# A change to a kernel

A Trainium2 kernel in Tile. Each change is traced through the code before it is run; then its result is given, and at the end why.

## The inputs

The reference program's inputs, by name, type and shape:

~~~text
x: float32 [8, 128, 36, 36]
L0_conv_c0: float32 [1, 128, 1, 1]
L0_conv_w_x: float32 [128, 128, 1, 1]
L0_conv_b_x: float32 [128]
L0_conv_w_qx: float32 [128, 128, 3, 3]
L0_conv_w_qc: float32 [128, 128, 3, 3]
L0_conv_w_kx: float32 [128, 128, 3, 3]
L0_conv_w_kc: float32 [128, 128, 3, 3]
L0_conv_w_vx: float32 [128, 128, 3, 3]
L0_conv_w_vc: float32 [128, 128, 3, 3]
L0_conv_w_z: float32 [128, 256, 1, 1]
L0_conv_b_z: float32 [128]
L0_conv_w_n: float32 [128, 256, 1, 1]
L0_conv_b_n: float32 [128]
L0_conv_w_h: float32 [128, 384, 1, 1]
L0_conv_b_h: float32 [128]
L0_conv_w_o: float32 [128, 128, 1, 1]
L0_conv_b_o: float32 [128]
L1_attn_mask: bool [4, 512]
L1_attn_Wq: float32 [128, 128]
L1_attn_bq: float32 [128]
L1_attn_Wk: float32 [128, 128]
L1_attn_bk: float32 [128]
L1_attn_w: float32 [128]
L1_attn_bw: float32 [1]
L1_ffn_gate_w: float32 [64, 128]
L1_ffn_gate_b: float32 [64]
L1_ffn_weight1: float32 [64, 129, 512]
L1_ffn_weight2: float32 [64, 513, 128]
~~~

## The kernel

This version passes the check below. Parts that the changes do not touch are left out, as marked.

~~~python
from collections import deque
from contextlib import ExitStack
import concourse.bass as bass
import concourse.tile as tile
from concourse import mybir
from concourse.masks import make_identity
from concourse._compat import with_exitstack
F32 = mybir.dt.float32
AF = mybir.ActivationFunctionType
ALU = mybir.AluOpType
AX = mybir.AxisListType
NB, C, H, W = 8, 128, 36, 36
N = H * W
HV, WV = H - 2, W - 2
HW = W // 2
D = HV * WV
CH = 432
NCH = N // CH
RC = H // NCH
T = 108
NT = N // T
TPC = CH // T
KT = [(j, min(128, N - j)) for j in range(0, N, 128)]
NKT = len(KT)
REM = KT[-1][1]
DT = 116
DTILES = [(o, min(DT, D - o)) for o in range(0, D, DT)]
NDT = len(DTILES)
KROWS = [(0, 12), (12, 11), (23, 11)]
G = 32
E, HID, O = 64, 512, 128
NHC = HID // 128
EG = 4
NGR = E // EG
NF = 8
FIVES = 4 * 5 * (NF // 2)
SLOTS = []
# ... lines 38 to 42 left out
NP = len(SLOTS)
IN_TURN = [m + i for m in range(NF // 2) for i in (0, NF // 2)]
LAG = 3
SHIFT = 6.5
DVE_PAIRS = (1, 4, 7, 10)
TURNS = (2, 5, 8, 11)
NEXT_AT = {k: IN_TURN[i : i + 2] for k, i in zip(TURNS, (1, 3, 5, 7))}
PACE = 400
HALVES = [slice(0, 64), slice(64, 128)]
REM_BANKS = [[(q + i, rows) for i in range(2) for rows in HALVES] for q in (0, 2)]
REM_BANKS.append([(NF // 2 + i, slice(0, 128)) for i in range(4)])
REM_SLOTS = [REM_BANKS[:2], REM_BANKS[2:]]
# ... lines 55 to 83 left out
):
# ... lines 85 to 87 left out
    const = ctx.enter_context(tc.tile_pool(name="const", bufs=1))
    small = ctx.enter_context(tc.tile_pool(name="small", bufs=3))
    dram = ctx.enter_context(
        tc.tile_pool(name="dram", bufs=1, space=bass.MemoryType.DRAM)
    )
    def loaded(ap, name, pool=const, tag=None):
        t = pool.tile(list(ap.shape), F32, tag=tag or name, name=name)
        nc.sync.dma_start(t, ap)
        return t
    kd = [dram.tile([NKT, 128, NF * 128], F32, tag=f"kd{b % 2}", name=f"kd{b}") for b in range(NB)]
    tokd = [dram.tile([N, C], F32, tag=f"tokd{b % 2}", name=f"tokd{b}") for b in range(NB)]
    t2d = [dram.tile([C, N], F32, tag=f"t2d{b}", name=f"t2d{b}") for b in range(NB)]
    gd = [dram.tile([E, N], F32, tag=f"gd{b}", name=f"gd{b}") for b in range(NB)]
    pooled_s = const.tile([128, E * NB + 32 - NB], F32, tag="pooled", name="pooled")
    nc.gpsimd.memset(pooled_s[:, E * NB :], 0.0)
    pooled = pooled_s[:, : E * NB].rearrange("p (e b) -> p e b", b=NB)
    ident = const.tile([128, 128], F32, tag="ident", name="ident")
    make_identity(nc, ident)
    with ExitStack() as loop, ExitStack() as score:
        def pool(name, bufs, stack=loop, side="left", space=bass.MemoryType.SB):
            return stack.enter_context(
                tc.tile_pool(name=name, bufs=bufs, side=side, space=space)
            )
# ... lines 111 to 123 left out
        def big_tile(name):
            return big.tile([128, NT * 128], F32, tag="big", name=name)
        def chunk_tile(name):
            return chunks.tile([128, CH], F32, tag="chunk", name=name)
        def aux(name):
            return ps_n.tile([128, 512], F32, tag="n", name=name)
        xs = {}
        def load_x(b):
            xs[b] = big_tile(f"x{b}")
            nc.sync.dma_start(xs[b][:, :N], x[b])
        raw_taps, turned_taps = {}, {}
        def load_raw_taps(w, name):
            h = big_tile(name)[:, : 12 * C].rearrange("p (y j c) -> p y j c", y=3, j=4)
            g = w.rearrange("i (y x) o -> i y x o", x=3)
            g1 = chunk_tile("g1")[:, : 3 * C].rearrange("p (y c) -> p y c", y=3)
            nc.sync.dma_start(h[:, :, 0, :], g[:, :, 0, :])
            nc.sync.dma_start(h[:, :, 3, :], g[:, :, 2, :])
            nc.sync.dma_start(g1, g[:, :, 1, :])
            raw_taps[name] = (h, g1)
# ... lines 143 to 157 left out
        bw_s = const.tile([128, 1], F32, tag="bw", name="bw_s")
# ... lines 159 to 161 left out
        eps = const.tile([128, 1], F32, tag="eps", name="eps")
        nc.gpsimd.memset(eps, 1e-5)
        ones = const.tile([128, 128], F32, tag="ones", name="ones")
        nc.gpsimd.memset(ones, 1.0)
        gavg = const.tile([C, C], F32, tag="gavg", name="gavg")
# ... lines 167 to 176 left out
        pairs = const.tile([128, 2, 2], F32, tag="pairs", name="pairs")
# ... lines 178 to 182 left out
        by_key = const.tile([128, 2, REM], F32, tag="by_key", name="by_key")
# ... lines 184 to 187 left out
        xpad = one.tile([C, H + 2, W + 2], F32, tag="xpad", name="xpad")
        nc.gpsimd.memset(xpad, 0.0)
        xwin = one.tile([C, 4, (H + 2) * HW], F32, tag="xwin", name="xwin")
        for r in (0, H + 1):
            nc.gpsimd.memset(xwin[:, :, r * HW : (r + 1) * HW], 0.0)
        hb = const.tile([C, 1], F32, tag="hb", name="hb")
        def context():
# ... lines 195 to 201 left out
            vc = small.tile([C, 1], F32, tag="vc", name="vc")
# ... lines 203 to 208 left out
        LNEXP = "natural_log_exp_and_others"
        nc.scalar.preload_act_table_set(LNEXP)
        def rsqrt(dst, var):
            nc.scalar.activation(dst, var, AF.Ln, bias=eps[: var.shape[0]])
            nc.scalar.activation(dst, dst, AF.Exp, scale=-0.5)
        TAKE = (False, 0)
        def step(rest=1):
            return (False, rest)
        def matmuls(rest=0):
            return (True, rest)
        behind = [0]
        def bmm(out, lhsT, rhs, **kw):
            behind[0] += max(out.free_size(), 128) + 20
            mm(out, lhsT, rhs, **kw)
        def turned_to(out, in_, identity):
            behind[0] += 148
            nc.tensor.transpose(out, in_, identity)
        def conv_turns(taps, rows, y0, dst, inner):
# ... lines 227 to 229 left out
            for j in range(4):
# ... lines 231 to 237 left out
                for (t0, cols), used in ((even, j < 3), (odd, j > 0)):
                    if used:
                        d = dst[:, :, cols]
                        m = ps[:, :, t0 : t0 + d.shape[-1]]
                        if j == 0 or (j == 1 and cols is odd[1]):
                            nc.vector.tensor_copy(d, m)
                        elif j == 2 and cols is odd[1]:
                            nc.vector.tensor_sub(d, d, m)
                        else:
                            nc.vector.tensor_add(d, m, d)
                yield matmuls()
        def turn_taps(name, eng):
            h, g1 = raw_taps[name]
            half = chunk_tile("half")[:, : 3 * C].rearrange("p (y c) -> p y c", y=3)
            eng.tensor_add(half, h[:, :, 0, :], h[:, :, 3, :])
            eng.tensor_scalar(half, half, 0.5, None, ALU.mult)
            eng.tensor_scalar(g1, g1, 0.5, None, ALU.mult)
            eng.tensor_add(h[:, :, 1, :], half, g1)
            eng.tensor_sub(h[:, :, 2, :], half, g1)
            turned_taps[name] = dram.tile([C, 12 * C], F32, tag=name, name=f"{name}_d")
            nc.sync.dma_start(turned_taps[name], h.rearrange("p y j c -> p (y j c)"))
        def load_taps(name):
            if name in raw_taps:
                return raw_taps.pop(name)[0]
            t = big_tile(name)[:, : 12 * C]
            nc.sync.dma_start(t, turned_taps[name])
            return t.rearrange("p (y j c) -> p y j c", y=3, j=4)
        taps = {}
        def normal(b):
# ... lines 267 to 272 left out
            st = small.tile([C, NCH, 6], F32, tag="gn_st", name="gn_st")
# ... lines 274 to 276 left out
            mv = small.tile([C, 2], F32, tag="gn_mv", name="gn_mv")
# ... lines 278 to 282 left out
            gm = small.tile([C, 1], F32, tag="gm", name="gm")
            nc.vector.tensor_copy(gm, pm[:, :1])
            dev = small.tile([C, 1], F32, tag="dev", name="dev")
# ... lines 286 to 293 left out
            rs = small.tile([C, 1], F32, tag="gn_rs", name="gn_rs")
# ... lines 295 to 304 left out
            bxn = small.tile([C, 1], F32, tag="bxn", name="bxn")
# ... lines 306 to 326 left out
        def grid(t, width):
            return t.rearrange("p (a b) -> p a b", b=width)
        def conv_keys(b):
            k = convolved["k"] = big_tile("k0")
            if b == 0:
                taps["k"] = load_taps("wk_t")
            for r0, nr in KROWS:
                yield from conv_turns(
                    taps["k"], (r0, nr), 1, grid(k[:, r0 * WV : (r0 + nr) * WV], WV), True
                )
        def tanh_parts(h):
            def exp():
                nc.scalar.activation(h, h, AF.Exp, scale=2.0)
            def log():
                nc.scalar.activation(h, h, AF.Ln, bias=ones[:, 0:1])
            def share():
                nc.scalar.activation(h, h, AF.Exp, scale=-1.0)
                nc.gpsimd.tensor_scalar(h, h, -2.0, 1.0, ALU.mult, ALU.add)
            return exp, log, share
        def layer0(b):
            r = xs[b][:, :N]
# ... lines 348 to 378 left out
            for c in range(NCH):
                cols = slice(c * CH, (c + 1) * CH)
                q = chunk_tile("q0")
                for says in conv_turns(wq_t, (c * RC, RC), 0, grid(q, W), False):
                    yield says
                    if late and says == TAKE:
                        late.popleft()()
                yield matmuls(1)
# ... lines 387 to 389 left out
                def total(j):
                    n = DTILES[j][1]
                    of = ex[0] if j == 1 else tot
                    nc.gpsimd.tensor_add(tot[:n], of[:n], ex[j][:n])
# ... lines 394 to 434 left out
                nc.vector.tensor_add(px[:, :CH], px[:, :CH], ax)
                nc.vector.tensor_scalar(hp[:, cols], px[:, :CH], hb, 15.0, ALU.add, ALU.min)
                if b == 0:
                    first_chunk_done(c, hp)
# ... lines 439 to 441 left out
            if b == 0:
                return
            while late:
                yield step(1)
# ... lines 446 to 457 left out
        def signs():
            sign = big_tile("sign")[:, : NF * 128]
            nc.gpsimd.memset(sign, 0.0)
            for n, first, half in ((5, 0, sign[:, : NF * 64]), (6, FIVES, sign[:, NF * 64 :])):
                groups = NF * 64 >> n
                for r in range(n):
                    v = half.rearrange("p (g h b l) -> p g h b l", g=groups, b=2, l=2**r)
                    for bit, value in ((0, -1.0), (1, 1.0)):
# ... lines 466 to 470 left out
                        )
            return sign
        feat = {}
        def features(sign):
            for name, wt_s in zip(("a_q", "a_k"), w_in):
# ... lines 476 to 481 left out
                a = const.tile([C, NF * 128], F32, tag=name, name=name)
# ... lines 483 to 488 left out
            wb = small.tile([128, 2], F32, tag="wb", name="wb")
# ... lines 490 to 497 left out
            cs_s = const.tile([128, NF], F32, tag="cs", name="cs_s")
            fb_s = const.tile([128, NF], F32, tag="fb", name="fb_s")
# ... lines 500 to 502 left out
            absw = small.tile([128, 1], F32, tag="absw", name="absw")
            nc.vector.tensor_scalar(absw, w1_s, -1.0, None, ALU.mult)
            nc.vector.tensor_tensor(absw, absw, w1_s, ALU.max)
            yield
            psw = aux("psw")
            mm(psw[:, :1], ones, absw, start=True, stop=True)
            yield
            eb_s = const.tile([128, 1], F32, tag="eb", name="eb_s")
# ... lines 511 to 513 left out
        def tokens(b):
            r = xs.pop(b)
            tok = big_tile("tok")[:, : NKT * C].rearrange("p (t c) -> p t c", c=C)
            st = small.tile([128, NKT, 6], F32, tag="ln_st", name="ln_st")
            mv = small.tile([128, NKT, 2], F32, tag="ln_mv", name="ln_mv")
            nc.gpsimd.memset(mv, 1.0)
            yield matmuls(2)
            for g in range(0, NKT, 4):
                tp = aux("tpl")
                some = list(range(g, min(g + 4, NKT)))
                for t in some:
                    o, n = KT[t]
# ... lines 526 to 550 left out
            rs = small.tile([128, NKT], F32, tag="ln_rs", name="ln_rs")
# ... lines 552 to 555 left out
            for g in range(0, NKT, 2):
                tp = aux("tpn")
                some = list(range(g, min(g + 2, NKT)))
                for t in some:
                    o, n = KT[t]
# ... lines 561 to 572 left out
            for g in range(0, NKT, 4):
                tp = aux("tpc")
                some = list(range(g, min(g + 4, NKT)))
                for t in some:
                    o, n = KT[t]
# ... lines 578 to 584 left out
            xr = two.tile([128, C + 1], F32, tag="xr", name="xr")
# ... lines 586 to 588 left out
        def first_tokens(c, hp):
            r = xs[0][:, :N]
            if c == 0:
                xh = big_tile("xh")[:, : NKT * (C + 1)].rearrange("p (t c) -> p t c", c=C + 1)
                nc.gpsimd.memset(xh[:, :, C : C + 1], 1.0)
                xr = two.tile([128, C + 1], F32, tag="xr", name="xr")
# ... lines 595 to 608 left out
            for some in ([(0, 1, 2)], [(3, 4, 5)], [(6, 7, 8), (9, 10)])[c]:
# ... lines 610 to 615 left out
                st = small.tile([128, 3, 6], F32, tag="ln_st", name="ln_st")
                mv = small.tile([128, 3, 2], F32, tag="ln_mv", name="ln_mv")
# ... lines 618 to 637 left out
                rs = small.tile([128, 3], F32, tag="ln_rs", name="ln_rs")[:, : len(some)]
# ... lines 639 to 659 left out
        def keys(b, tiles):
            xT = prepared[b][1]
            yield matmuls(1)
            for t in tiles:
                o, n = KT[t]
                first = (b, t) == (0, order[0])
                if first:
                    kf_of[0] = kfp.tile([128, NF, 128], F32, tag="kf", name="kf")
                for q0 in (0, NF // 2):
                    some = slice(q0, q0 + NF // 2)
                    pk = aux("pk1").rearrange("p (q t) -> p q t", t=128)
                    for q in range(NF // 2):
                        bmm(pk[:, q, :n], feat["a_k"][:, (q0 + q) * 128 : (q0 + q + 1) * 128],
                           xT[:, o : o + n], start=True, stop=True)
                    yield TAKE
                    if first:
                        ks = kf_of[0][:, some, :]
                    else:
                        ks = kstp.tile([128, NF // 2, 128], F32, tag="ks", name="ks")
                    nc.scalar.activation(ks[:, :, :n], pk[:, :, :n], AF.Exp)
                    kd3 = kd[b][t].rearrange("p (q t) -> p q t", t=128)[:, some, :]
                    if n == REM:
                        for x in range(2):
                            nc.gpsimd.tensor_scalar(
                                ks[:, :, (x + 1) * n : (x + 2) * n], ks[:, :, :n],
                                pairs[:, min(q0, 1), x : x + 1], None, ALU.mult,
                            )
                        nc.sync.dma_start(kd3[:, :, : 2 * n], ks[:, :, n : 3 * n])
                    else:
                        nc.sync.dma_start(kd3, ks)
                    if q0 > 0:
                        made.add((b, t))
                    yield matmuls()
        def query_block(b, c, q, qf):
            xT = prepared[b][1]
            pq = aux("pq1")
            bmm(pq[:, :CH], feat["a_q"][:, q * 128 : (q + 1) * 128], xT[:, c * CH : (c + 1) * CH],
               start=True, stop=True)
            yield TAKE
            nc.scalar.activation(qf[:, 0, :], pq[:, :CH], AF.Exp, bias=feat["fb_s"][:, q : q + 1])
            nc.gpsimd.tensor_scalar(
                qf[:, 1, :], qf[:, 0, :], feat["cs_s"][:, q : q + 1], None, ALU.mult
            )
            yield matmuls()
# ... lines 704 to 720 left out
        def weigh(pa, i, some, es, xh, xr):
            for j in some:
                if j < NKT - 1:
                    e, v = es[j][:, i * T : (i + 1) * T], xh[:, j, :]
                else:
                    rows = slice(32 * i, 32 * i + REM)
                    e, v = es[j][rows, :T], xr[rows]
                bmm(pa, e, v, start=(j == some[0]), stop=(j == some[-1]))
        def attend(b, c, es):
            xh, _, xr = prepared[b]
            if c == 0:
                t2 = big_tile("t2").rearrange("p (t c) -> p t c", c=128)
                mv = two.tile([T, NT, 2], F32, tag="t2_mv", name="t2_mv")
# ... lines 734 to 738 left out
            for i, at in enumerate(own):
                if i in early:
                    parts, sums = (order[NKT - 2 :],), early[i]
                else:
                    parts = (range(6), range(6, NKT))
                    sums = two.tile([T, C + 1], F32, tag="sums", name="sums")
# ... lines 745 to 752 left out
                inv = small.tile([T, 1], F32, tag="inv", name="inv")
# ... lines 754 to 757 left out
                st = small.tile([T, 6], F32, tag="t2_st", name="t2_st")
# ... lines 759 to 765 left out
        def gating(b):
            yield from gate_logits(b, range(NCH))
            yield from gate_tokens(b)
        logits = {}
        def gate_logits(b, chunks):
            t2, mv = attended[b]
            if b not in logits:
                logits[b] = (
                    big_tile("probs")[:E],
                    small.tile([E, NCH], F32, tag="mx", name="mx"),
# ... lines 776 to 779 left out
            rs = small.tile([T, len(tiles)], F32, tag="t2_rs", name="t2_rs")
            rsqrt(rs, mv[:, tiles[0] : tiles[-1] + 1, 1])
            yield matmuls()
            def turned(c, name):
                tp = aux("tp2")
                for j in range(TPC):
                    turned_to(tp[:, j * T : (j + 1) * T], t2[:T, c * TPC + j, :], ident[:T, :T])
                return tp, chunk_tile(name)
            at_end = b == NB - 1 and chunks[-1] == NCH - 1
            for c in chunks:
                tp, tt = turned(c, "t2T")
                yield TAKE
                if at_end:
                    for t in tiles:
                        nc.vector.tensor_scalar(
                            t2[:T, t, :], t2[:T, t, :], mv[:, t, 0:1],
                            rs[:, t - tiles[0] : t - tiles[0] + 1], ALU.subtract, ALU.mult,
                        )
                nc.vector.tensor_copy(tt, tp[:, :CH])
                nc.sync.dma_start(t2d[b][:, c * CH : (c + 1) * CH], tt)
                yield matmuls(1)
                for j0 in () if at_end else range(0, TPC, 2):
                    tp = aux("tp3")
                    for j in (j0, j0 + 1):
                        turned_to(tp[:T, j * C : (j + 1) * C], tt[:, j * T : (j + 1) * T], ident)
                    yield TAKE
                    behind[0] += 500
                    for j in (j0, j0 + 1):
                        t = c * TPC + j
                        nc.vector.tensor_scalar(
                            t2[:T, t, :], tp[:T, j * C : (j + 1) * C],
                            mv[:, t, 0:1], rs[:, t - tiles[0] : t - tiles[0] + 1],
                            ALU.subtract, ALU.mult,
                        )
                    yield matmuls()
            for c in chunks:
                tp, xc = turned(c, "xc")
                yield TAKE
                nc.vector.tensor_copy(xc, tp[:, :CH])
                yield matmuls(2)
                pg = aux("pg")
                bmm(pg[:E, :CH], gw_s, xc, start=True, stop=True)
                yield TAKE
                nc.vector.tensor_scalar(
                    pr[:, c * CH : (c + 1) * CH], pg[:E, :CH], gb_s, None, ALU.add, ALU.max,
                    accum_out=mx[:, c : c + 1],
                )
                if b == NB - 1:
                    nc.vector.max(
                        out=pr[:, N + 8 * c : N + 8 * c + 8], in_=pr[:, c * CH : (c + 1) * CH]
                    )
                yield matmuls()
        def keep_awake(n):
            ps = aux("idle")
            for i in range(n):
                mm(ps, ones, feat["a_k"][:, :512], start=True, stop=True)
        def gate_tokens(b):
            t2, _ = attended.pop(b)
            scores, mx = logits.pop(b)
            pr = scores[:, :N]
            nm = small.tile([E, 1], F32, tag="nm", name="nm")
            yield step()
            nc.vector.tensor_reduce(nm, mx, AX.X, ALU.max, negate=True)
            yield step(2)
            top = small.tile([E, 8], F32, tag="top", name="top")
            inv = small.tile([E, 1], F32, tag="ginv", name="ginv")
            if b == NB - 1:
                each = chunk_tile("each")[:E, :E]
            tot = small.tile([E, NCH], F32, tag="tot", name="tot")
            gt = big_tile("gt")[:E, :N]
            if b == NB - 1:
                keep_awake(6)
                nc.vector.max(out=top, in_=scores[:, N : N + 8 * NCH])
                nc.vector.match_replace(out=gt, in_to_replace=top, in_values=pr, imm_value=-1e30)
                all_of = big_tile("all")[:E, :N]
                nc.scalar.activation(all_of, pr, AF.Exp, bias=nm, accum_out=tot[:, 0:1])
                nc.vector.reciprocal(inv, tot[:, 0:1])
                nc.vector.tensor_scalar(each, ident[:E, :E], inv, None, ALU.mult)
                for g in range(2):
                    cols = slice(g * N // 2, (g + 1) * N // 2)
                    nc.scalar.activation(gt[:, cols], gt[:, cols], AF.Exp, bias=nm)
                    nc.vector.tensor_sub(gt[:, cols], all_of[:, cols], gt[:, cols])
                nc.scalar.activation(all_of, gt, AF.Copy, scale=inv)
            else:
                parts = [slice(c * CH, (c + 1) * CH) for c in range(NCH)]
                tops = gt[:, : NCH * 8].rearrange("p (c k) -> p c k", k=8)
                for c, cols in enumerate(parts):
                    nc.scalar.activation(
                        pr[:, cols], pr[:, cols], AF.Exp, bias=nm, accum_out=tot[:, c : c + 1]
                    )
                    yield step()
                yield step()
                nc.vector.tensor_reduce(inv, tot, AX.X, ALU.add)
                nc.vector.reciprocal(inv, inv)
                for cols in parts:
                    yield step()
                    nc.gpsimd.tensor_scalar(pr[:, cols], pr[:, cols], inv, None, ALU.mult)
                for c, cols in enumerate(parts):
                    yield step()
                    nc.vector.max(out=tops[:, c, :], in_=pr[:, cols])
                nc.vector.max(out=top, in_=gt[:, : NCH * 8])
                yield step()
                nc.vector.match_replace(out=gt, in_to_replace=top, in_values=pr, imm_value=0.0)
                for cols in parts:
                    yield step()
                    nc.gpsimd.tensor_sub(gt[:, cols], pr[:, cols], gt[:, cols])
            nc.sync.dma_start(gd[b], all_of if b == NB - 1 else gt)
            yield matmuls(3)
            half = NT // 2
            gT = []
            if b == NB - 1:
                ps = aux("each")
                mm(ps[:T, :E], ones[:E, :T], each, start=True, stop=True)
                shares = chunk_tile("shares")[:T, :E].rearrange("p (x e) -> p x e", x=1)
                nc.vector.tensor_copy(shares[:, 0, :], ps[:T, :E])
            for g in range(2):
                tp = aux("tpg")
                for j in range(half):
                    t = g * half + j
                    turned_to(
                        tp[:T, j * E : (j + 1) * E], gt[:, t * T : (t + 1) * T], ident[:E, :E]
                    )
                yield TAKE
                gT.append(chunk_tile("gT")[:T, : half * E].rearrange("p (t e) -> p t e", e=E))
                turned_gt = tp[:T, : half * E].rearrange("p (t e) -> p t e", e=E)
                if b == NB - 1:
                    nc.vector.tensor_mul(gT[g], turned_gt, shares.to_broadcast([T, half, E]))
                else:
                    nc.vector.tensor_copy(gT[g], turned_gt)
                yield matmuls(g)
            pp = aux("ppool")
            for t in range(NT):
                bmm(pp[:, :E], t2[:T, t, :], gT[t // half][:, t % half, :],
                    start=(t == 0), stop=(t == NT - 1))
            yield TAKE
            nc.vector.tensor_copy(pooled[:, :, b], pp[:, :E])
            yield matmuls()
        res = []
        w1s, w2s, ffn_bias = {}, {}, []
        def first_weights():
            t = one.tile(list(xwin.shape), F32, tag="xwin", name="w0").rearrange(
                "p j n -> p (j n)"
            )
            w1s[0] = t[:, : EG * HID].rearrange("p (e h) -> p e h", e=EG)
            nc.sync.dma_start(w1s[0], weight1[:EG, :128, :].rearrange("e d h -> d e h"))
            b1_s = t[:E, EG * HID : (EG + 1) * HID]
            nc.sync.dma_start(b1_s, weight1[:, 128, :])
            b2_s = t[:, (EG + 1) * HID : (EG + 1) * HID + O]
            for h in range(2):
                nc.sync.dma_start(b2_s[E * h : E * (h + 1)], weight2[:, HID, :])
            ffn_bias.extend((b1_s, b2_s))
        def residuals(n):
            for b in range(n):
                res.append(big_tile("res")[:, :N])
                nc.sync.dma_start(res[b], t2d[b])
                yield step()
        def drain(*gens):
            for g in gens:
                for _ in g:
                    pass
        order = list(range(NKT - 1))
        order.insert(5, NKT - 1)
        units = [(b, c, j) for b in range(NB) for c in range(NCH) for j in order]
        slots = []
        for u, (b, c, j) in enumerate(units):
            slots += [(u, k) for k in range(len(REM_SLOTS) if j == NKT - 1 else NP)]
        kf_of, qf_of, lq_of, live = {}, {}, {}, {}
        def banks(u, k):
            return 2 if units[u][2] < NKT - 1 else len(REM_SLOTS[k])
        group_of, ends = [], set()
        for p, (u, k) in enumerate(slots):
            rem = units[u][2] == NKT - 1
            alone = not rem and k % 3 == 0
            first = alone or (k == 0 if rem else k % 3 == 1)
            group_of.append((p, 0) if first else (group_of[-1][0], banks(u, k - 1)))
            if alone or not first:
                ends.add(p)
        def prefetch(u):
            if u < len(units) and u not in kf_of:
                b, c, j = units[u]
                assert (b, j) in made
                n = 128 if j < NKT - 1 else 32
                kf = kfp.tile([128, NF, 128], F32, tag="kf", name="kf")
                nc.sync.dma_start(
                    kf[:, :, :n], kd[b][j].rearrange("p (q t) -> p q t", t=128)[:, :, :n]
                )
                kf_of[u] = kf
        def new_block(b, c, q):
            qf = qfp.tile([128, 2, CH], F32, tag="qf", name="qf")
            qf_of[b, c, q] = qf
            return query_block(b, c, q, qf)
        def products(u, k, part, outs):
            b, c, j = units[u]
            kf = kf_of[u]
            if j < NKT - 1:
                q, rows = SLOTS[k]
                for h in range(2):
                    mm(outs[h][:, :CH], kf[rows[h], q, :], qf_of[b, c, q][rows[h], part, :],
                       start=True, stop=True)
                return
            for out, bank in zip(outs, REM_SLOTS[k]):
                for i, (q, rows) in enumerate(bank):
                    mm(out[32 * i : 32 * i + 32, :CH], kf[rows, q, :32],
                       qf_of[b, c, q][rows, part, :], start=True, stop=True)
        def denominators(p):
            if p >= len(slots):
                return
            u, k = slots[p]
            d = ps_d.tile([128, 2, 512], F32, tag="d", name="d")
            n = banks(u, k)
            products(u, k, 0, [d[:, h, :] for h in range(n)])
            g, o = group_of[p]
            if g == p:
                alone = p in ends
                lq_of[g] = lp.tile(
                    [128, 2 if alone else 4, CH], F32, tag="lq1" if alone else "lq", name="lq"
                )
            lq = lq_of[g]
            nc.scalar.activation(lq[:, o : o + n, :], d[:, :n, :CH], AF.Ln)
            if p in ends:
                some = lq[:, : o + n, :]
                nc.scalar.activation(some, some, AF.Exp, scale=-1.0)
        def numerators(p):
            ns = [ps_n.tile([128, 512], F32, tag="n", name="n") for _ in range(banks(*slots[p]))]
            products(*slots[p], 1, ns)
            return [ps[:, :CH] for ps in ns]
        def ending(u):
            return nc.vector if u == len(units) - 1 else nc.gpsimd
        def terms(p, ns):
            u, k = slots[p]
            g, o = group_of[p]
            lq = lq_of[g]
            mult = nc.vector.tensor_mul
            rem = units[u][2] == NKT - 1
            if k in DVE_PAIRS and not rem:
                if k == DVE_PAIRS[0]:
                    live["d"] = acc.tile([128, CH], F32, tag="accd", name="accd")
                    mult(live["d"], ns[0], lq[:, o, :])
                    mult(ns[1], ns[1], lq[:, o + 1, :])
                    nc.vector.tensor_add(live["d"], ns[1], live["d"])
                else:
                    for h in range(2):
                        mult(ns[h], ns[h], lq[:, o + h, :])
                    for h in range(2):
                        nc.vector.tensor_add(live["d"], ns[h], live["d"])
            else:
                rp = rpp.tile([128, 2, CH], F32, tag="rp", name="rp")
                for h, n in enumerate(ns):
                    mult(rp[:, h, :], n, lq[:, o + h, :])
                if rem:
                    live.setdefault("rem", []).extend(rp[:, h, :] for h in range(len(ns)))
                elif k == 0:
                    live["r"] = rp
                elif k == 2:
                    live["p"] = acc.tile([128, 2, CH], F32, tag="accp", name="accp")
                    nc.gpsimd.tensor_add(live["p"], live["r"], rp)
                else:
                    ending(u if k == NP - 1 else 0).tensor_add(live["p"], live["p"], rp)
            if p in ends:
                lq_of.pop(g)
        def sums(u):
            s = live.pop("p")
            ending(u).tensor_add(s[:, 0, :], s[:, 0, :], s[:, 1, :])
            d = live.pop("d")
            ending(u).tensor_add(d, s[:, 0, :], d)
            return d
        es = {}
        def exps(p, u, d):
            b, c, j = units[u]
            while urgent and (b, c) != (0, 0) and len(es.get((b, c), ())) == 1:
                urgent.run(p)
            e = etp.tile([128, CH], F32, tag="e", name="e")
            nc.scalar.activation(e[:, : d.shape[-1]], d, AF.Exp, bias=feat["eb_s"])
            es.setdefault((b, c), {})[j] = e
            if (b, c) == (NB - 1, NCH - 1) and len(es[b, c]) == NKT - 2:
                urgent.append(attend_early(b, c, es[b, c]))
            if len(es[b, c]) == NKT:
                urgent.append(attend(b, c, es.pop((b, c))))
        def rem_scores(p, u, rps):
            yield matmuls()
            ps = aux("rem")
            for h, rp in enumerate(rps):
                for i in range(TPC):
                    mm(ps[32 * i : 32 * i + 32, :T], by_key.rearrange("p x m -> p (x m)"),
                       rp[:, i * T : (i + 1) * T], start=(h == 0), stop=(h == len(rps) - 1))
            behind[0] += 3 * (T + 20)
            yield TAKE
            exps(p + 2, u, ps[:, :T])
            yield matmuls()
        class Lane(deque):
            wants_matmuls, ready = True, 0
            def run(self, p):
                says = next(self[0], None)
                if says is None:
                    self.popleft()
                self.wants_matmuls, rest = says or (True, 0)
                self.ready = p + rest
            def due(self, p, wants_matmuls):
                return self and self.wants_matmuls == wants_matmuls and self.ready <= p
        first_of_all, urgent, gates, background = lanes = [Lane() for _ in range(4)]
        balance = [0]
        def take_turns(p, k):
            for lane in lanes:
                if lane.due(p, False) and (k not in DVE_PAIRS or lane is first_of_all):
                    lane.run(p)
        def matmul_turn(p, turn, among):
            balance[0] = min(balance[0] + PACE, 3 * PACE)
            while turn:
                for lane in among:
                    paced = balance[0] < 0
                    if lane is not first_of_all and paced or lane is gates and urgent:
                        continue
                    if lane.due(p, True):
                        break
                else:
                    return
                before = behind[0]
                lane.run(p)
                while lane.due(p, False):
                    lane.run(p)
                balance[0] -= behind[0] - before
        drain(normal(0))
        for name in ("wv_t", "wq_t"):
            turn_taps(name, nc.gpsimd)
        sign = signs()
        drain(conv_keys(0))
        aside = deque([context(), features(sign)])
        def first_chunk_done(c, hp):
            if c == NCH - 1:
                urgent.append(first_tokens(c, hp))
                return
            aside.append(first_tokens(c, hp))
            if c == 1:
                aside.append(keys(0, order[:1]))
                aside.extend(new_block(0, 0, q) for q in IN_TURN[:4])
        rest = 0
        for i, _ in enumerate(layer0(0)):
            if rest > 0 or i <= 24 or not aside:
                rest -= 1
                continue
            says = next(aside[0], 0)
            if says == 0:
                aside.popleft()
            elif says is not None:
                rest = 2 * says[1]
        left = list(aside)
        for i in range(4):
            next(urgent[0])
            drain(*left[i : i + 1])
        drain(*left[4:])
        first_of_all.extend(new_block(0, 0, q) for q in IN_TURN[4:])
        for p in range(LAG):
            denominators(p)
        drain(keys(0, order[1:3]))
        prefetch(1)
        urgent.appendleft(keys(0, order[3:5]))
        urgent.append(keys(0, order[5:]))
        pending = deque()
        for p, (u, k) in enumerate(slots):
            b, c, j = units[u]
            rem = j == NKT - 1
            if k == 0:
                prefetch(u + 2)
                if c == 0 and j == 1:
                    if b > 0:
                        gates.append(gating(b - 1))
                    if b == NB - 1:
                        gates.append(residuals(4))
                        first_weights()
                    if b + 1 < NB:
                        background.extend(
                            (normal(b + 1), conv_keys(b + 1), layer0(b + 1), tokens(b + 1),
                             keys(b + 1, range(NKT)))
                        )
            take_turns(p, k)
            denominators(p + LAG)
            ns = numerators(p)
            terms(p, ns)
            if pending and pending[0][0] <= p:
                exps(p, *pending.popleft()[1:])
            last = p + 1 == len(slots) or slots[p + 1][0] != u
            if j == order[-1] and u + 1 < len(units):
                for q in NEXT_AT.get(k, ()):
                    first_of_all.append(new_block(*units[u + 1][:2], q))
            elif j == order[-2] and last and u + 2 < len(units):
                first_of_all.append(new_block(*units[u + 2][:2], IN_TURN[0]))
            behind_rem = k == 0 and u > 0 and units[u - 1][2] == NKT - 1
            matmul_turn(
                p, k == 1 if rem else k in TURNS or behind_rem,
                lanes[:1] if behind_rem else lanes,
            )
            if last and rem:
                first_of_all.append(rem_scores(p, u, live.pop("rem")))
            elif last:
                pending.append((p + 7, u, sums(u)))
        while pending:
            exps(p, *pending.popleft()[1:])
        take_turns(len(slots), 0)
        assert not first_of_all and not gates and not background
        score.close()
        wts = ctx.enter_context(
            tc.tile_pool(name="wts", bufs=10, side="right", reuse_waits="tile")
        )
        hidp = ctx.enter_context(tc.tile_pool(name="hidp", bufs=2, side="right"))
        ps_last = ctx.enter_context(
            tc.tile_pool(name="ps_last", bufs=4, side="right", space=bass.MemoryType.PSUM)
        )
        to_load = deque()
        for g in range(1, NGR + 2):
            if g < NGR:
                to_load.append((w1s, g))
            if g >= 2:
                to_load.append((w2s, g - 2))
        def load_next():
            of, g = to_load.popleft()
            es = slice(g * EG, (g + 1) * EG)
            of[g] = wts.tile([128, EG, HID], F32, tag="w", name="w")
            if of is w1s:
                nc.sync.dma_start(of[g], weight1[es, :128, :].rearrange("e d h -> d e h"))
            else:
                nc.sync.dma_start(
                    of[g], weight2[es, :HID, :].rearrange("e (p c) o -> p e (c o)", c=NHC)
                )
        keep_awake(4)
        urgent.run(len(slots))
        for _ in range(10):
            load_next()
        b1_s, b2_s = ffn_bias
        drain(*urgent)
        gates = [[etp.tile([128, CH], F32, tag="e", name="gates") for _ in range(NCH)]
                 for _ in range(NB // 2)]
        def load_gates(b):
            half = slice(E * (b % 2), E * (b % 2) + E)
            for c in range(NCH):
                nc.sync.dma_start(gates[b // 2][c][half], gd[b][:, c * CH : (c + 1) * CH])
        for b in range(NB - 1):
            load_gates(b)
        drain(gate_tokens(NB - 1))
    last = ctx.enter_context(tc.tile_pool(name="last", bufs=1))
    ends_p = ctx.enter_context(tc.tile_pool(name="ends", bufs=2))
    ps_more = ctx.enter_context(
        tc.tile_pool(name="ps_more", bufs=4, space=bass.MemoryType.PSUM)
    )
    def aux(name, of=ps_last):
        return of.tile([128, 512], F32, tag="aux", name=name)
    for b in range(len(res), NB):
        res.append(big_tile("res")[:, :N])
        nc.sync.dma_start(res[b], t2d[b])
    load_gates(NB - 1)
    by_image = last.tile([O, NB, E], F32, tag="by_image", name="by_image")
    hidden, hidden_t, outs = {}, {}, deque()
    def inner(g):
        ph = aux("phid")
        of_group = ident[:E, g * EG : (g + 1) * EG].rearrange("p (q x) -> p q x", x=1)
        which = hidp.tile([E, EG * 32], F32, tag="which", name="which")
        nc.gpsimd.tensor_copy(
            which.rearrange("p (q x) -> p q x", q=EG), of_group.to_broadcast([E, EG, 32])
        )
        mm(ph, which, b1_s, start=True, stop=False)
        for q in range(EG):
            o = (g * EG + q) * NB
            mm(ph[32 * q : 32 * q + 32, :], pooled_s[:, o : o + 32], w1s[g][:, q, :],
               start=False, stop=True)
        x = hidp.tile([128, HID], F32, tag="hid", name="hid")
        nc.scalar.activation(x, ph, AF.Gelu)
        hidden[g] = x
    def turned(g):
        x = hidden.pop(g)
        pt = aux("phT", ps_more)
        for c in range(NHC):
            nc.tensor.transpose(pt[:, c * 128 : (c + 1) * 128], x[:, c::NHC], ident)
        xt = hidp.tile([128, NHC, 128], F32, tag="hidT", name="hidT")
        nc.vector.tensor_copy(xt.rearrange("p c b -> p (c b)"), pt)
        hidden_t[g] = xt
    def outer(g):
        xt = hidden_t.pop(g)
        po = aux("pout")[:, :O]
        for c in range(NHC):
            for q in range(EG):
                mm(po[32 * q : 32 * q + 32, :], xt[:, c, 32 * q : 32 * q + 32],
                   w2s[g][:, q, c * O : (c + 1) * O],
                   start=(c == 0), stop=(c == NHC - 1))
        of_group = ends_p.tile([128, O], F32, tag="outs", name="outs")
        nc.vector.tensor_copy(of_group, po)
        outs.append((g, of_group))
    def sort_outs():
        g, of_group = outs.popleft()
        pt = aux("poT", ps_more)[:, :128]
        nc.tensor.transpose(pt, of_group, ident)
        nc.vector.tensor_copy(
            by_image[:, :, g * EG : (g + 1) * EG].rearrange("o b q -> o q b"),
            pt.rearrange("o (q x) -> o q x", q=EG)[:, :, :NB],
        )
    for g in range(NGR + 2):
        if g < NGR:
            inner(g)
        if 0 <= g - 2:
            outer(g - 2)
        if 0 <= g - 1 < NGR:
            turned(g - 1)
        if len(outs) > 1 or g == NGR + 1:
            sort_outs()
        for _ in range(min(1 + (g >= 2), len(to_load))):
            load_next()
    while outs:
        sort_outs()
    eos = []
    for h in range(NB // 2):
        pt = aux("peo", ps_more)[:, :O]
        nc.tensor.transpose(
            pt, by_image[:, 2 * h : 2 * h + 2, :].rearrange("o b e -> o (b e)"), ident
        )
        eos.append(last.tile([128, O], F32, tag=f"eo{h}", name="eo"))
        nc.vector.tensor_add(eos[h], pt, b2_s)
    for h in range(NB // 2):
        for c in range(NCH):
            cols = slice(c * CH, (c + 1) * CH)
            pfs = [aux("pf", of)[:, :CH] for of in (ps_last, ps_more)]
            for i in range(2):
                half = slice(E * i, E * i + E)
                mm(pfs[i], eos[h][half], gates[h][c][half], start=True, stop=True)
            for i in range(2):
                r = res[2 * h + i][:, cols]
                if i == 1 and c < NCH - 1:
                    held = ends_p.tile([128, CH], F32, tag="held", name="held")
                    nc.scalar.activation(held, pfs[i], AF.Copy)
                    nc.gpsimd.tensor_add(r, held, r)
                else:
                    nc.vector.tensor_add(r, pfs[i], r)
        for b in (2 * h, 2 * h + 1):
            nc.sync.dma_start(out[b], res[b])
def kernel(**inputs):
    import numpy as _np
    import concourse.bacc as _bacc
    import concourse.tile as _tile
    from concourse import mybir as _mybir
    from concourse.bass_utils import run_bass_kernel_spmd as _run
    a = {name: _np.asarray(v) for name, v in inputs.items()}
    def taps(w):
        return w.transpose(1, 2, 3, 0).reshape(C, 9, C)
    def column(v):
        return v.reshape(-1, 1)
    conv = {k[len("L0_conv_") :]: v for k, v in a.items() if k.startswith("L0_conv_")}
    att = {k[len("L1_attn_") :]: v for k, v in a.items() if k.startswith("L1_attn_")}
    weight1, weight2 = a["L1_ffn_weight1"], a["L1_ffn_weight2"]
    laid = {
        "x": a["x"].reshape(NB, C, N),
        "c0": conv["c0"].reshape(C, 1),
        "w_x": conv["w_x"].reshape(C, C).T,
        "b_x": column(conv["b_x"]),
        "w_q": taps(conv["w_qx"]),
        "w_k": taps(conv["w_kx"]),
        "w_v": taps(conv["w_vx"]),
        "w_vc": taps(conv["w_vc"]),
        "w_h": conv["w_h"].reshape(C, 3, C).transpose(2, 1, 0),
        "b_h": column(conv["b_h"]),
        "w_o": conv["w_o"].reshape(C, C).T,
        "b_o": column(conv["b_o"]),
        "wq1": att["Wq"].T,
        "bq1": column(att["bq"]),
        "wk1": att["Wk"].T,
        "bk1": column(att["bk"]),
        "w1v": column(att["w"]),
        "bw": att["bw"].reshape(1, 1),
        "gate_w": a["L1_ffn_gate_w"].T,
        "gate_b": column(a["L1_ffn_gate_b"]),
        "weight1": weight1,
        "bias1": weight1[:, 128, :].reshape(E, NHC, 128).transpose(2, 0, 1),
        "weight2": weight2,
        "bias2": weight2[:, HID, :].T,
    }
    nc = _bacc.Bacc("TRN2", target_bir_lowering=False, num_devices=1)
    arrays, args = {}, []
    for name, v in laid.items():
        v = _np.ascontiguousarray(v)
        arrays[f"in_{name}_dram"] = v
        args.append(
            nc.dram_tensor(
                f"in_{name}_dram", v.shape, _mybir.dt.from_np(v.dtype), kind="ExternalInput"
            ).ap()
        )
    args.append(nc.dram_tensor("out_0_dram", (NB, C, N), F32, kind="ExternalOutput").ap())
    with _tile.TileContext(nc) as tc:
        kernel_body(tc, *args)
    r = _run(nc, [arrays], core_ids=[0])
    return r.results[0]["out_0_dram"].reshape(NB, C, H, W)
~~~

## The check

Each version is built for the chip and then run in the instruction-level simulator with its race detector on. The run must end, and the outputs must be finite and agree with the reference within bounds. A version can fail by a data race, a semaphore race, a deadlock, NaN or inf, wrong values, a read of memory that it has not written, or a refusal by the build. The simulator fills memory that was never written with NaN and refuses most reads of bytes that still belong to an earlier tile. Tile gives a tile its slot at its first write; tiles of one tag take their slots in the order in which the code first writes them, while other ready work may be reordered; a deadlock over slots is found when the kernel is built. The race detector takes semaphore waits and drains, with what follows from them, as order. Queue order serves between TensorE's matmuls and transposes, except in the row-tile case below; on another engine it does not order a compute instruction's write after an earlier compute instruction's read, whatever the distance. It also counts as data races, when nothing orders them, two engines on one PSUM bank and 32-partition quadrant, reads included; two matmuls from different row tiles of one tiling mode into one bank and quadrant; and two Pool instructions in which different Q7 cores both read or both write the same 16 partitions, the cores being counted from each operand's start partition. A wait on an engine's compute instruction covers its earlier compute instructions. Most reads of SBUF or PSUM bytes last written under another tensor's name are refused, padding included.

## Change 1, to the kernel above

~~~diff
--- before.py
+++ after.py
@@ -981,9 +981,12 @@
                 for i, (q, rows) in enumerate(bank):
                     mm(out[32 * i : 32 * i + 32, :CH], kf[rows, q, :32],
                        qf_of[b, c, q][rows, part, :], start=True, stop=True)
-        def denominators(p):
-            if p >= len(slots):
-                return
+        ahead = [0]
+        def denominators(upto):
+            for p in range(ahead[0], min(upto + 1, len(slots))):
+                one_of_denominators(p)
+            ahead[0] = max(ahead[0], upto + 1)
+        def one_of_denominators(p):
             u, k = slots[p]
             d = ps_d.tile([128, 2, 512], F32, tag="d", name="d")
             n = banks(u, k)
@@ -1128,8 +1131,7 @@
             drain(*left[i : i + 1])
         drain(*left[4:])
         first_of_all.extend(new_block(0, 0, q) for q in IN_TURN[4:])
-        for p in range(LAG):
-            denominators(p)
+        denominators(LAG - 1)
         drain(keys(0, order[1:3]))
         prefetch(1)
         urgent.appendleft(keys(0, order[3:5]))
@@ -1164,8 +1166,11 @@
             elif j == order[-2] and last and u + 2 < len(units):
                 first_of_all.append(new_block(*units[u + 2][:2], IN_TURN[0]))
             behind_rem = k == 0 and u > 0 and units[u - 1][2] == NKT - 1
+            turn = k == 1 if rem else k in TURNS or behind_rem
+            if turn and p >= NP:
+                denominators(p + LAG + 1)
             matmul_turn(
-                p, k == 1 if rem else k in TURNS or behind_rem,
+                p, turn,
                 lanes[:1] if behind_rem else lanes,
             )
             if last and rem:
~~~

### Trace

1. The diff, hunk by hunk.
 - Hunk 1: the old `denominators(p)` becomes `one_of_denominators(p)`. A new `denominators(upto)` issues every slot from `ahead[0]` through `upto`. The body still touches `ps_d` tag "d", `lp` tags "lq1"/"lq", `kf_of` and `qf_of`.
 - Hunk 2: the prologue loop over `range(LAG)` becomes `denominators(LAG - 1)`.
 - Hunk 3: `turn` is computed before the call. If it is true and `p >= NP`, `denominators(p + LAG + 1)` runs before `matmul_turn`. No tile, shape, pool or semaphore is declared anew.

2. Is any slot skipped or issued twice? The prologue calls with `upto` 2: slots 0, 1, 2, and `ahead[0]` is 3. At p=0 the call with 3 issues range(3, 4), which is slot 3. At a turn slot p, `ahead[0]` is p+4 after the normal call; the extra call issues range(p+4, p+5) and sets p+5. At p+1 the normal call has upto = p+4, range(p+5, p+5), empty, and max keeps p+5. At p+2 it issues p+5. Two turns in a row would work the same way. At the end, `min(upto + 1, len(slots))` stops the range, so the removed `if p >= len(slots): return` is replaced. Each slot is issued once, in order.

3. What moves, then? Slot p+4's denominators move from after the next iteration's `take_turns` to just before this iteration's `matmul_turn`. The move crosses `matmul_turn(p)`, the rem or `sums(u)` tail, the `prefetch` at k=0, lane appends, the one `first_weights()` call and `take_turns(p+1)`. It stays after `terms(p)` and before `terms(p+1)`.

4. How many slots has a unit? The `SLOTS` lines (38 to 42) are left out. `TURNS` ends at 11, and the feature layout (blocks 0 to 3 in groups of 32 rows, 4 to 7 in groups of 64) gives 16 + 8 = 24 products, two per slot, which suggests NP = 12. NKT is 11 with REM 16, so `order` is 0..4, 10, 5..9; the rem unit has two slots.

5. Is `kf_of` filled for slot p+4?
 - Ordinary unit u, k=2 and k=5: slots 6 and 9 of u itself.
 - k=8: slot 0 of u+1; `prefetch(u + 2)` has run at every k=0, so u+1 was loaded one unit earlier.
 - k=11 before the rem unit: p+1 and p+2 are rem slots, p+3 and p+4 are slots 0 and 1 of u+2. `prefetch(u + 2)` ran at this unit's k=0, so the key exists.
 - rem k=1: p+4 is slot 3 of u+1. behind_rem k=0: slot 4 of u itself.
 The crossed `prefetch` at the next k=0 loads a unit still further on. No key is missing.

6. Could slot p+4 read a `qf` tile not yet written? This is the serious question: `new_block` fills `qf_of` when called, but the Exp that writes `qf[:, 0, :]` is traced only when the generator runs, and the extra call sits before `matmul_turn`. It matters at j = order[-1].
 - `IN_TURN[0]` is appended at the last slot of order[-2]; k=11 is a turn, so `matmul_turn` runs it there: `lane.run(p)` traces the matmul, and `while lane.due(p, False)` traces the Exp and the Pool multiply.
 - `NEXT_AT` appends blocks 1 and 2 of `IN_TURN` at k=2, 3 and 4 at k=5, 5 and 6 at k=8, and 7 at k=11. `first_of_all` is exempt from the pace test, so the `while turn` loop finishes both in that turn.
 - At k=8 the extra call needs next-unit slot 0; blocks 0 to 4 are written.
 - At k=11 it needs next-unit slot 3; blocks 0 to 6 are written, and block 7 is not yet.

7. Does slot 3 perhaps need block 7, `SLOTS` being unprinted? The prologue settles it. Before the loop only `IN_TURN[:4]` have been run for the first chunk; `IN_TURN[4:]` wait in `first_of_all` until the turn at p=2. Yet at p=0, 1, 2 the normal calls issue slots 3, 4, 5, before that turn. The passing order therefore shows that slots 0 to 5 need only the first four blocks. Block 7 is not needed by slot 3.

8. Is the first chunk safe? `p >= NP` holds the extra call back through unit 0. By p=12 the turn at p=2 has run the remaining four blocks, and `prefetch(1)` and `prefetch(2)` have been issued. The rem unit in mid-chunk needs all eight blocks, long present.

9. Can earlier issue exhaust the `lq` slots and deadlock? Pool sizes are in left-out lines, so lifetimes are compared instead. When slot p+4 was issued before the change, `terms(p)` had already been traced and slots p+1 to p+3 were outstanding; now exactly the same holds. The crossed instructions do not read `lq` (`terms` does). So the releases a new "lq" or "lq1" tile needs precede it in code as before. A second member of a group uses `lq_of[g]` made by the slot just before it, and `lq_of.pop(g)` happens only in `terms` of the ending slot. No new slot wait arises.

10. `ps_d`: a "d" tile is freed by its Ln, traced in the same function call. That Ln waits only for its own matmuls and an `lq` slot, which depends on `terms` at or before p. Those do not depend on the query blocks or gates that now come after. ScalarE's queue gets Ln (and perhaps Exp) ahead of the query Exp; no wait runs backwards, so no cycle closes.

11. `qf` and `kf` reuse: the moved access is a read, and it now comes earlier than before, ahead of later first writes of either tag. A later writer of the slot waits on all readers through the tile release, wherever the reader stands. Nothing is shortened.

12. PSUM conflicts and neighbours. On TensorE the moved matmuls now stand between numerators(p) and the turn's matmuls. They write "d" tiles; the others write tag "n" tiles of `ps_n`. The two pools hold distinct banks. Within the slot, `products` still sends the 64-row tiles to `outs[0]` and `outs[1]`, separate banks, and the rem form keeps different 32-partition quadrants. The Trainium skill's PSUM page names the same bank and quadrant as the collision unit; the move pairs none anew. Slot reuse of "d" is still separated by the Ln's read.

13. Remaining places. `behind[0]` is untouched because `products` uses `mm`, so pacing is unchanged. `turn` passes the same expression to `matmul_turn`. Arithmetic and summation order per tile are unchanged. The omitted bodies of attend, gate_logits and the rest call none of the altered printed functions as far as the shown lines go.

14. Weighing: every suspicion closed. The riskiest new access is next-unit slot 3 reading `qf` at k=11 before block 7 is made; the order of `first_of_all.extend(new_block(0, 0, q) for q in IN_TURN[4:])` against the early slots closes it. The forecast is that the version builds, runs and agrees with the reference.

Verdict before the run: it passes the check (chance of passing: 90 in 100).

### Result

The version passed the check. It also gave the right result on a Trainium2 chip.

## Why change 1 passed

A near version read memory that it had not written, or went out of bounds:

~~~text
RuntimeError: Attempt to read data for sbuf tensor qf_990 (id: 122) accessed memory that's uninitialized
~~~

From that version to this one:

~~~diff
--- before.py
+++ after.py
@@ -1168,5 +1168,5 @@
             behind_rem = k == 0 and u > 0 and units[u - 1][2] == NKT - 1
             turn = k == 1 if rem else k in TURNS or behind_rem
-            if turn:
+            if turn and p >= NP:
                 denominators(p + LAG + 1)
             matmul_turn(
~~~

The easiest break was the first turn, p=2. Before the loop only `IN_TURN[:4]` (blocks 0, 4, 1, 5) had been written. `first_of_all.extend(new_block(0, 0, q) for q in IN_TURN[4:])` had entered the other four tiles in `qf_of`, but their Exp and multiply are traced only in the `matmul_turn` of p=2.

With `if turn:` alone, p=2 calls `denominators(6)` just before that turn, so slot 6 is issued. It likely reads block 2 or 6. `SLOTS` is not printed, and the message names only `qf_990` as uninitialized.

`if turn and p >= NP:` leaves slot 6 to the normal call at p=3, as in the original kernel, after the turn has written the tiles.

At later chunk ends the turns have written the blocks at positions 0 to 4 of `IN_TURN` (position 0 appended in the unit before, the rest by `NEXT_AT`) before the extra call at k=8, which issues next slot 0. They have written positions 0 to 6 before the call at k=11, which issues slot 3. Slots 0 to 5 need only the first four, as the prologue and the loop's p=0, 1, 2 show.

The deciding rule comes from the code and the message: the instruction writing a tile must be issued before its reader. Tile cannot order a read after a write that is traced later.

The trace in hindsight. Steps 6 to 8 decided it. Step 8 closed the first chunk with the guard and the turn at p=2, but never ran slot 6 there without the guard. Step 14 ranked "next-unit slot 3" riskiest; the near run shows the sharper place was slot 6 at p=2.

Step 12's "the 64-row tiles" disagrees with step 4: blocks 0 to 3 have 32-row groups, so by that count 8 of the 12 slots likely use 32-row tiles, and the remainder products use 64 or 128 rows. The separate-bank argument stands.

Steps 4, 9 and 12 rested in part on left-out lines (`SLOTS`, pool sizes). The pass settles the slot-deadlock doubt of steps 9 and 10 for this build.

To carry over. When a change issues a consumer one step earlier in a software pipeline, check the first trip too: whether the generator that writes its tile has already run, not only whether the tile has been entered in a table.
